# A change to a kernel

A Trainium2 kernel in raw Bass. Each change is traced through the code before it is run; then its result is given, and at the end why.

## The kernel

This version passes the check below. Parts that the changes do not touch are left out, as marked.

~~~python
from contextlib import ExitStack
import concourse.bass as bass
from concourse import mybir
P = 128
B, S, D, C = 4, 256, 256, 128
T = B * S
NT = T // P
KD = D // P
HALF = T // 2
TPH = HALF // P
LN_EPS = 1e-5
ROUND = 12582912.0
# ... lines 13 to 23 left out
class Steps:
    def __init__(self, eng, sem):
        self.eng, self.sem, self.n = eng, sem, 0
    def mark(self, ins):
        ins.then_inc(self.sem, 1)
        self.n += 1
    def settle(self):
        self.eng.wait_ge(self.sem, self.n)
# ... lines 32 to 34 left out
def build(nc, a, out):
    with ExitStack() as ctx:
        def sb(name, shape, dt=F32):
            return ctx.enter_context(nc.sbuf_tensor(name, shape, dt))
        s_out = ctx.enter_context(nc.semaphore("out_stored"))
        held = []
        def sem(name):
            held.append(nc.alloc_semaphore(name=name))
            return held[-1]
# ... lines 44 to 53 left out
        hT = sb("hT", [P, KD, T])
        ctxT = sb("ctxT", [P, T])
        yssm = sb("yssm", [P, KD, T])
        ident = sb("ident", [P, P])
        identb = sb("identb", [P, P], BF16)
        iota = sb("iota", [P, P])
        pcol = sb("pcol", [P, 1])
        cnt1 = sb("cnt1", [P, P])
        tri, ones = sb("tri", [P, P], BF16), sb("ones", [P, P], BF16)
        tg = sb("tg", [P, 8])
# ... lines 64 to 69 stand in the diff
        g8 = sb("g8", [P, 8])
        rt3, rt7 = sb("rt3", [P, KD, 16]), sb("rt7", [P, KD, 8])
        h_rows = nc.dram_tensor("h_rows", (T, D), F32).ap()
        y_rows = nc.dram_tensor("y_rows", (31 * P, D), F32).ap()
        bias3 = sb("bias3", [P, 16])
        WORDS_B = WORDS_C = 13056
        low = ExitStack()
        regB = low.enter_context(nc.sbuf_tensor("regB", [P, WORDS_B], F32))
        high = ExitStack()
        regC = high.enter_context(nc.sbuf_tensor("regC", [P, WORDS_C], F32, side="right"))
        class Arena:
            def __init__(self, *regs):
                self.regs = [[r, 0, r.shape[1]] for r in regs]
            def take(self, shape, dt=F32):
                n = 1
                for s in shape:
                    n *= s
                words = n if dt in (F32, I32, U32) else (n + 1) // 2
                words = (words + 7) // 8 * 8
                for r in self.regs:
                    if r[1] + words <= r[2]:
                        v = r[0][:, r[1]:r[1] + (n if dt in (F32, I32, U32) else n // 2)]
                        r[1] += words
                        break
                else:
                    raise ValueError(f"arena full for {shape}: {[(q[1], q[2]) for q in self.regs]}")
                if dt != F32:
                    v = v.bitcast(dt)
                if len(shape) > 1:
                    names = "abcde"[:len(shape)]
                    v = v.rearrange(f"p ({' '.join(names)}) -> p {' '.join(names)}",
                                    **{k: s for k, s in zip(names[1:], shape[1:])})
                return v
# ... lines 103 to 127 left out
        def turn_on_tensor(pe, src, bank0, s_src, src_at, s_turned, dst_psum=None, idn=None, after=None):
# ... lines 129 to 146 left out
        def load_packed(sp, s_pk):
            for i, nm in enumerate(("gate", "up", "down")):
                sp.dma_start(raw[i], a[f"L0_{nm}_pk"]).then_inc(s_pk[i], 16)
                for g in range(8):
                    sp.dma_start(scl[i][16 * g:16 * g + 16, :],
                                 a[f"L0_{nm}_sc"][g, :].partition_broadcast(16)).then_inc(s_pk[i], 16)
# ... lines 153 to 171 left out
        def stage0():
# ... lines 173 to 179 left out
            s_c, s_x, s_in = sem("s0_context"), sem("s0_x"), sem("s0_constants")
            s_var, s_sd, s_h = sem("s0_var"), sem("s0_sd"), sem("s0_h")
            s_proj, s_qk, s_en, s_mx = sem("s0_proj"), sem("s0_qk"), sem("s0_en"), sem("s0_mx")
            s_exp, s_att, s_hTp, s_hT = sem("s0_exp"), sem("s0_att"), sem("s0_hTp"), sem("s0_hT")
            s_pk = [sem(f"s0_pk{i}") for i in range(3)]
            s_aTp, s_aT, s_mix, s_v = sem("s0_aTp"), sem("s0_aT"), sem("s0_mix"), sem("s0_v")
            s_tg = sem("s0_gates")
            with nc.Block("stage0") as block:
                @block.sync
                def _(sp):
# ... lines 190 to 194 left out
                    sp.dma_start(g8[:, 0:4], a["g_xattn"].partition_broadcast(P)).then_inc(s_in, 16)
                    sp.dma_start(g8[:, 4:8], a["g_ffn"].partition_broadcast(P)).then_inc(s_in, 16)
                    load_packed(sp, s_pk)
                @block.scalar
                def _(act):
# ... lines 200 to 212 left out
                    for i in range(NT // 2):
                        act.wait_ge(s_hTp, i + 1)
                        nc.scalar.copy(hT[:, :, i * 2 * P:(i + 1) * 2 * P], turned(i)).then_inc(s_hT, 1)
# ... lines 216 to 243 left out
                def _(dve):
# ... lines 245 to 265 left out
                    for b in range(B):
# ... lines 267 to 269 left out
                                                       tg[:, 0:1], xb, ALU.mult, ALU.add)
                    dequant_on_vector(dve, v, dq, s_pk, range(2, 6))
        NST, DTR, TAPS = 16, 8, 4
        NBC = 2 * NST
        arS = Arena(regC)
# ... lines 275 to 280 stand in the diff
             0.0118477560374, -0.0067441046525, 0.00401169096238, -0.00325434358357, 0.00198669635839)
        LDEG = len(L) - 1
        def stage1():
            ar = Arena(regC[:, arS.regs[0][1]:])
            gel = ar.take([2, HALF])
            itm = ar.take([2, HALF])
            HB = B // 2
            RD = 6
            arB, arP = Arena(regB, ar.regs[0][0][:, ar.regs[0][1]:]), Arena(regB)
            dA = arB.take([RD, KD, HB, S])
            dBu, hs = arB.take([KD, HALF]), arB.take([KD, HALF])
            hc = arB.take([2, KD, HALF])
            LP = S + TAPS - 1
            xpad = arP.take([KD, B, LP])
            sA, sB = arP.take([T]), arP.take([T])
            zpos = arP.take([KD, T])
            bcf = arP.take([T])
            in_w = arB.take([KD * P])
            xp_w = arB.take([KD, 3 * NBC + DTR])
            dt_w = arB.take([D])
# ... lines 301 to 306 stand in the diff
                sem("s1_" + n) for n in ("brow", "crow", "bu", "dA", "ready", "scan", "hc", "y"))
# ... lines 308 to 314 stand in the diff
            unit_of = [SCAN0 + g * (LAST - SCAN0) // NGR for g in range(NGR)]
            def groups_at(u):
                return [g for g in range(NGR) if unit_of[g] == u]
            def half(v, k, hf):
                return v[:, k, hf * HALF:(hf + 1) * HALF]
            pair = ps[:, 6:8, :].rearrange("p b n -> p (b n)")
            with nc.Block("stage1") as block:
                @block.sync
                def _(sp):
# ... lines 324 to 329 stand in the diff
                        hf, n = divmod(g, NST)
                        if g == 0:
                            act.wait_ge(s_ready, 1)
                        if g >= RD:
                            act.wait_ge(s_scan, g - RD + 1)
                        for k in range(KD):
                            src = half(dt, k, hf).rearrange("p (b l) -> p b l", b=HB)[:, :, 1:S]
                            nc.scalar.activation(dA[:, g % RD, k, :, 1:S], src, ACT.Exp,
                                                 scale=alog[:, k, n:n + 1]).then_inc(s_dA, 1)
                    def step_exponent(k):
                        act.wait_ge(s_pre, k + 1)
                        w = (sA, sB)[k]
                        nc.scalar.activation(w, pair, ACT.Abs, bias=cw[:, k, TAPS + 1:TAPS + 2]).then_inc(s_e, 1)
                        act.wait_ge(s_e, k + 1)
                        nc.scalar.activation(dt[:, k, :], w, ACT.Exp, scale=-1.0).then_inc(s_dt, 1)
                    norm_on_scalar(act, s_var, s_sd)
                    for k in range(KD):
                        act.wait_ge(s_xi, k + 1)
                        nc.scalar.copy(xpad[:, k, :, TAPS - 1:LP], pair.rearrange("p (b l) -> p b l", b=B)).then_inc(s_xc, 1)
                    for i in range(NT // 2):
                        act.wait_ge(s_hTp, i + 1)
                        nc.scalar.copy(hT[:, :, i * 2 * P:(i + 1) * 2 * P], turned(2 + i)).then_inc(s_hT, 1)
# ... lines 352 to 355 left out
                    for u in range(0, NU, 2):
                        for w in (u, u + 1):
                            act.wait_ge(s_gu, w + 1)
                            if w >= 2:
                                act.wait_ge(s_itm, w - 1)
                            nc.scalar.activation(gel[:, w % 2, :], ps[:, 2 + 2 * (w % 2), :],
# ... lines 362 to 367 stand in the diff
                            due = [g for g in range(NGR) if unit_of[g] <= u + 3]
                            for g in due[issued:]:
                                decays(g)
                            issued = len(due)
                @block.tensor
                def _(pe):
                    def row(g, j):
                        hf, n = divmod(g, NST)
# ... lines 376 to 383 left out
                    def project_context(k):
                        if k >= 1:
                            pe.wait_ge(s_xc, k)
                        for hf in range(2):
                            m = nc.tensor.matmul(ps[:, 6 + hf, :], in_w[:, k * P:(k + 1) * P],
                                                 ctxT[:, hf * HALF:(hf + 1) * HALF], start=True, stop=True)
                        m.then_inc(s_xi, 1)
                    def project_bc():
                        pe.wait_ge(s_z, KD)
                        for hf in range(2):
                            for k in range(KD):
                                m = nc.tensor.matmul(ps[0:3 * NBC + DTR, 6 + hf, :], xp_w[:, k, :],
                                                     half(u_ssm, k, hf), start=k == 0, stop=k == KD - 1)
# ... lines 397 to 402 stand in the diff
                        for hf in range(2):
                            m = nc.tensor.matmul(ps[:, 6 + hf, :], dt_w[dtr, k * P:(k + 1) * P],
                                                 dtl[dtr, hf * HALF:(hf + 1) * HALF], start=True, stop=True)
                        m.then_inc(s_pre, 1)
                    pe.wait_ge(s_w, 96)
# ... lines 408 to 452 left out
                def _(dve):
# ... lines 454 to 473 left out
                    def split_rows_2():
# ... lines 475 to 479 left out
                        dve.sem_inc(s_bcs, 1)
                    def softplus(k, part):
# ... lines 482 to 489 left out
                            v.link(nc.vector.tensor_tensor(w, w, q, ALU.mult))
                        for c in {0: (8, ), 1: (7, 6, 5, 4), 2: (3, 2, 1)}[part]:
                            v.link(nc.vector.scalar_tensor_tensor(w, w, L[c], q, ALU.add, ALU.mult))
                        if part == 2:
                            v.link(nc.vector.scalar_tensor_tensor(w, w, L[0], t, ALU.add, ALU.mult))
# ... lines 495 to 500 stand in the diff
                    convolve(0)
                    convolve(1)
                    def add_half(hf):
                        dve.wait_ge(s_down, NHC * (hf + 1))
                        for i in range(2):
# ... lines 506 to 509 left out
                    def scan_group(g):
# ... lines 511 to 515 left out
                        dve.sem_inc(s_bu, 1)
# ... lines 517 to 521 left out
                        dve.sem_inc(s_scan, 1)
# ... lines 523 to 535 left out
                    for u in range(NU):
# ... lines 537 to 546 left out
                        elif u < SCAN0:
                            softplus(*divmod(u - SP, 3))
                            if u == SCAN0 - 1:
                                v.link(nc.vector.memset(dA[:, :, :, :, 0:1].rearrange("p a b c d -> p (a b c) d"), 0.0))
                                dve.sem_inc(s_ready, 1)
# ... lines 552 to 562 left out
                def _(pool):
                    for g in range(NGR):
# ... lines 565 to 571 left out
                        nc.gpsimd.dma_start(y, hc[:, g % 2], accum_op=ALU.add).then_inc(s_y, 16)
                    pool.wait_ge(s_y, 16 * NGR)
        QEPS, QMAX = 1e-6, 127.0
        def stage2():
# ... lines 576 to 594 left out
            (s_var, s_sd, s_h, s_hTp, s_hT, s_fs, s_v, s_am, s_s, s_xs, s_xsP, s_q, s_qP, s_qT, s_mm, s_rowP, s_row,
             s_gus, s_sil, s_am2, s_s2, s_as, s_asP, s_q2, s_q2P, s_q2T, s_mm2, s_row2P, s_row2, s_tokx, s_tokw, s_rec, s_sc) = (
                sem("s2_" + n) for n in ("var sd h hTp hT fs v am s xs xsP q qP qT mm rowP row gus sil am2 s2 as asP q2 "
# ... lines 598 to 604 left out
            with nc.Block("stage2") as block:
# ... lines 606 to 610 left out
                def _(act):
                    norm_on_scalar(act, s_var, s_sd)
                    for i in range(4):
                        act.wait_ge(s_hTp, i + 1)
                        nc.scalar.copy(hT[:, :, i * 2 * P:(i + 1) * 2 * P], turned(i)).then_inc(s_hT, 1)
                    act.wait_ge(s_am, 1)
                    nc.scalar.activation(am[:, 3, :], am[:, 2, :], ACT.Sqrt).then_inc(s_s, 1)
                    def scale_rows(r, src, tk, q):
                        act.wait_ge(s_rec, r + 1)
                        for t in range(NT // 2, NT):
                            nc.scalar.activation(q[:, t, :], src[:, t, :], ACT.Copy,
                                                 scale=tk[:, 2, t:t + 1]).then_inc(s_sc, 1)
                    for j in range(2):
                        scale_rows(j, feature_rows(j), tok[:, j], q1[:, j])
                    for j, dst in enumerate((xqT, wqT)):
                        for i in range(4):
                            act.wait_ge(s_qP, 4 * j + i + 1)
                            nc.scalar.copy(dst[:, :, i * 2 * P:(i + 1) * 2 * P], turned(4 * j + i, psb)).then_inc(s_qT, 1)
                        if j == 0:
                            act.wait_ge(s_rowP, 1)
                            nc.scalar.copy(rows[:, 0, :], ps[:, 0:2, :].rearrange("p b n -> p (b n)")).then_inc(s_row, 1)
# ... lines 632 to 637 left out
                    for j, dst in enumerate((aqT, dqT)):
                        act.wait_ge(s_q2P, j + 1)
                        nc.scalar.copy(dst, psb[:, 4 + j, 0:T]).then_inc(s_q2T, 1)
                        if j == 0:
                            act.wait_ge(s_row2P, 1)
                            nc.scalar.copy(rows[:, 1, :], ps[:, 6:8, :].rearrange("p b n -> p (b n)")).then_inc(s_row2, 1)
                @block.tensor
                def _(pe):
                    turn_on_tensor(pe, h, 0, s_h, lambda t: t + 1, s_hTp)
                    def turn_back(src, bank0, sem_src, at):
                        pe.wait_ge(sem_src, at)
# ... lines 649 to 703 left out
                def _(dve):
                    v = Steps(dve, s_v)
                    norm_on_vector(dve, v, s_var, s_sd, s_h)
                    def channel_scales(m, s_ready, s_root):
                        v.link(nc.vector.tensor_scalar(m[:, 0:2, :], m[:, 0:2, :], QEPS, None, ALU.max))
                        v.link(nc.vector.reciprocal(m[:, 1, :], m[:, 1, :]))
                        nc.vector.tensor_tensor(m[:, 2, :], m[:, 0, :], m[:, 1, :], ALU.mult).then_inc(s_ready, 1)
# ... lines 711 to 713 left out
                    def row_scales(tk, amax_src, s_ready=None):
# ... lines 715 to 717 left out
                        if s_ready is not None:
                            nc.vector.tensor_copy(tk[:, 0, :], tk[:, 1, :]).then_inc(s_ready, 1)
# ... lines 720 to 754 left out
                    dve.sem_inc(s_gus, 1)
# ... lines 756 to 761 left out
                    nc.vector.tensor_tensor(tiles(wd2, S), tiles(ctxT[:, :], S),
                                            am2[:, 2, :].unsqueeze(2).broadcast_to([P, B, S]), ALU.mult).then_inc(s_as, 1)
# ... lines 764 to 780 left out
        def stage6():
            ar = Arena(regC)
            sil, gated = ar.take([NT, D]), ar.take([NT, D])
            s_var, s_sd, s_h, s_sil, s_gt, s_gP, s_v = (sem("s6_" + n) for n in ("var sd h sil gt gP v").split())
# ... lines 785 to 825 left out
        def load_w3(sp):
# ... lines 827 to 833 left out
            sp.dma_start(bias3[:, :], a["L1_bias"].partition_broadcast(P)).then_inc(s_w3, 16)
# ... lines 835 to 851 left out
        def mx_limit(dst, tmp, am, s_done):
            nc.vector.tensor_tensor(dst, tmp, mx_wide(am, 2, tmp.shape[1]), ALU.min).then_inc(s_done, 1)
# ... lines 854 to 860 left out
        QW = 2 * FF * KD // NQ5
# ... lines 862 to 864 left out
        def quantize_w5(dve, v, u, raw5, wq5, tmp5, am5, s_wq):
            piece, step = divmod(u - 2, 2)
            if not 0 <= piece < NQ5:
                return
            part = lambda w: blocks(w.rearrange("p j n -> p (j n)")[:, piece * QW:(piece + 1) * QW])
# ... lines 870 to 894 left out
        def moe_stage(tag, E, NC, W, router, gate_col, s_weights, loads, ar, parts, sel_name,
# ... lines 896 to 905 left out
            if with_w5:
                raw5, wq5, tmp5, am5 = ar.take([2, KD * FF]), ar.take([2, KD * FF], BF16), ar.take([QW]), ar.take([3, QW // BLK])
                s_wq, s_wqT = sem(f"{tag}_wq"), sem(f"{tag}_wqT")
            (s_var, s_sd, s_h, s_hTp, s_hT, s_v, s_lg, s_ein, s_exp, s_comb, s_cTp, s_cT, s_gu, s_gel, s_itm, s_down,
             s_add, s_tw, s_hL, s_wH, s_wL, s_sl, s_sel, s_zero) = (sem(f"{tag}_" + n) for n in (
# ... lines 911 to 916 left out
            with nc.Block(tag) as block:
# ... lines 918 to 929 left out
                def _(act):
                    def high_part(u):
# ... lines 932 to 935 left out
                        nc.scalar.copy(wP[HI][:, u % RING, :], W[:, u % NC, :]).then_inc(s_wH, 1)
# ... lines 937 to 939 left out
                    for i in range(NT // 2):
                        act.wait_ge(s_hTp, i + 1)
                        nc.scalar.copy(hT[:, :, i * 2 * P:(i + 1) * 2 * P], turned(2 + i)).then_inc(s_hT, 1)
                    act.wait_ge(s_ein, 1)
                    if shared:
                        nc.scalar.activation(ex, lg, ACT.Exp).then_inc(s_exp, 1)
                    else:
                        nc.scalar.activation(col[:, 1, :], col[:, 0, :], ACT.Exp).then_inc(s_exp, 1)
# ... lines 948 to 955 left out
                    nc.scalar.copy(cS[0:KC, :], ps[0:KC, 6:8, :].rearrange("p b n -> p (b n)")).then_inc(s_cT, 1)
# ... lines 957 to 1109 left out
        def sparse_moe(tag, E, F, NB, W, WE, router, gate_col, s_weights, loads, ar, shared=False, bias=None,
# ... lines 1111 to 1115 left out
            NG, NY = 4, 4
# ... lines 1117 to 1142 left out
            if with_w5:
                raw5, wq5, tmp5, am5 = ar.take([2, KD * FF]), ar.take([2, KD * FF], BF16), ar.take([QW]), ar.take([3, QW // BLK])
                s_wq, s_wqT = sem(f"{tag}_wq"), sem(f"{tag}_wqT")
            NS = NT if shared else 0
            (s_var, s_sd, s_h, s_hTp, s_hT, s_v, s_lg, s_ein, s_exp, s_hrow, s_unit, s_both, s_rank, s_tokr, s_ohr, s_inv, s_eb, s_rid,
             s_xTp, s_xT, s_gu, s_sil, s_itm, s_iTp, s_iT, s_y, s_yo, s_x) = (sem(f"{tag}_" + n) for n in (
                 "var sd h hTp hT v lg ein exp hrow unit both rank tokr ohr inv eb rid "
                 "xTp xT gu sil itm iTp iT y yo x").split())
            s_got = [sem(f"{tag}_got{i}") for i in range(NG)]
            s_st = [sem(f"{tag}_stored{i}") for i in range(NY)]
            s_yk = [sem(f"{tag}_yk{i}") for i in range(NT)]
            over = lambda v: v.unsqueeze(2).broadcast_to([P, NT, E])
            xrows = out.rearrange("b (h p) d -> p (b h) d", p=P)
            with nc.Block(tag) as block:
# ... lines 1157 to 1174 left out
                def _(pool):
                    pool.wait_ge(s_hrow, 32)
                    pool.wait_ge(s_rid, 1)
                    for b in range(NB):
                        if b >= NG:
                            pool.wait_ge(s_xTp, b - NG + 1)
                        nc.gpsimd.indirect_dma_start(xg[:, b % NG, :], None, h_rows,
                                                     bass.IndirectOffsetOnAxis(rowid[:, b:b + 1], 0)).then_inc(s_got[b % NG], 16)
# ... lines 1183 to 1192 left out
                def _(act):
                    norm_on_scalar(act, s_var, s_sd)
                    for i in range(NT // 2):
                        act.wait_ge(s_hTp, i + 1)
                        nc.scalar.copy(hT[:, :, i * 2 * P:(i + 1) * 2 * P], turned(2 + i)).then_inc(s_hT, 1)
                    act.wait_ge(s_ein, 1)
                    if shared:
                        nc.scalar.activation(ex, lg, ACT.Exp).then_inc(s_exp, 1)
                    else:
                        nc.scalar.activation(col[:, 1, :], col[:, 0, :], ACT.Exp).then_inc(s_exp, 1)
# ... lines 1203 to 1223 left out
                def _(pe):
# ... lines 1225 to 1249 left out
                    def turn_rows(u):
                        pe.wait_ge(s_got[u % NG], 16 * (u // NG + 1))
# ... lines 1252 to 1287 left out
                    at = {}
# ... lines 1289 to 1430 left out
        NH, HD, NDCA = 16, 16, 16
        HPAD = 2 * HD
        SCALE4, EPS4 = HD ** -0.5, 1e-6
        NMAIN = S - NDCA
        VW = 2 * (HD + 1)
        HC, KS, KA = 64, 3 * HD, 3 * HD + 4
        HPB = P // HC
        NBLK = NH // HPB
        def stage4(k4T, q4T, regD):
            ar = Arena(regA, regD, regC)
            qpad, kpad = ar.take([2, 2, NH, HC]), ar.take([2, 2, NH, HC])
# ... lines 1442 to 1467 stand in the diff
            NHB = B * NH
            NSET, NVB = 2 + 8 + 4, 4
            TK, TQ, MAX0, TM = 0, 2, 4, 13
            def flat(v):
                return v.rearrange("p a b -> p (a b)")
            with nc.Block("stage4") as block:
                @block.sync
                def _(sp):
                    sp.dma_start(wkv, a["q4_wkv"]).then_inc(s_wk, 16)
                    sp.dma_start(wdca, a["q4_wdca"]).then_inc(s_wk, 16)
                    sp.dma_start(mask, a["q4_mask"]).then_inc(s_w, 16)
                    sp.dma_start(wq, a["q4_wq"]).then_inc(s_w, 16)
                    row = lambda nm: a[nm].partition_broadcast(P)
                    sp.dma_start(bkv[:, 0, :], row("q4_bkv")).then_inc(s_w, 16)
                    sp.dma_start(bkv[0:NMAIN - P, 1, :], a["q4_bkv"].partition_broadcast(NMAIN - P)).then_inc(s_w, 16)
                    sp.dma_start(bkv[NMAIN - P:P, 1, :], a["q4_bdca"].partition_broadcast(NDCA)).then_inc(s_w, 16)
                    sp.dma_start(bq, row("q4_bq")).then_inc(s_w, 16)
                    sp.dma_start(bo, row("q4_bo")).then_inc(s_w, 16)
                    sp.dma_start(qn, row("q4_qn")).then_inc(s_w, 16)
                    sp.dma_start(kn[:, 0], row("q4_kn")).then_inc(s_w, 16)
# ... lines 1488 to 1493 stand in the diff
                    nc.gpsimd.tensor_copy(ctxm[:, :, 0:NMAIN - P], c[:, :, 0:NMAIN - P]).then_inc(s_ctx, 1)
                    nc.gpsimd.memset(ctxm[:, :, NMAIN - P:P], 0.0).then_inc(s_ctx, 1)
                    nc.gpsimd.memset(ctxd[:, :, 0:NMAIN - P], 0.0).then_inc(s_ctx, 1)
                    nc.gpsimd.tensor_copy(ctxd[:, :, NMAIN - P:P], c[:, :, NMAIN - P:P]).then_inc(s_ctx, 1)
                    for v_ in (qpad, kpad):
# ... lines 1499 to 1511 left out
                    def add_biases(b):
                        for t in (2 * b, 2 * b + 1):
                            pool.wait_ge(s_kve, t + 1)
                            nc.gpsimd.tensor_tensor(kv[:, t, :], kv[:, t, :], bkv[:, t % 2, :], ALU.add).then_inc(s_kb, 1)
                        pool.wait_ge(s_qe, b + 1)
                        nc.gpsimd.tensor_tensor(q[:, 2 * b:2 * b + 2, :], q[:, 2 * b:2 * b + 2, :],
                                                bq.unsqueeze(1).broadcast_to([P, 2, D]), ALU.add).then_inc(s_kb, 1)
                    def place_values(b):
                        pool.wait_ge(s_kb, 3 * (b + 1))
                        for t in (2 * b, 2 * b + 1):
                            for j in range(2):
                                mk = mask[:, t % 2, j:j + 1]
                                src = kv[:, t, :].rearrange("p (g d) -> p g d", d=HPAD)[:, :, HD:HPAD]
                                c0 = j * (HD + 1)
                                nc.gpsimd.tensor_scalar(vaug[:, t, :, c0:c0 + HD], src, mk, None,
                                                        ALU.mult).then_inc(s_va, 1)
                    add_biases(0)
                    add_biases(1)
                    place_values(0)
                    add_biases(2)
# ... lines 1532 to 1537 stand in the diff
                    def keep_kv(t):
                        act.wait_ge(s_kv, t + 1)
                        nc.scalar.copy(kv[:, t, :], ps[:, t % 4, :]).then_inc(s_kve, 1)
                    def keep_q(b):
                        act.wait_ge(s_q, b + 1)
                        nc.scalar.copy(flat(q[:, 2 * b:2 * b + 2, :]), ps[:, 4 + b, :]).then_inc(s_qe, 1)
                    def squares(b):
                        act.wait_ge(s_sqi, 2 * b + 2)
                        for i, src in enumerate((kview, groups(q))):
                            nc.scalar.activation(sq[:, i, :].rearrange("p (g d) -> p g d", d=HD),
                                                 src[:, NG * b:NG * (b + 1), :], ACT.Square).then_inc(s_sq, 1)
                    def roots(b):
                        act.wait_ge(s_qv, b + 1)
                        nc.scalar.activation(dev[:, b], st[:, 0], ACT.Sqrt).then_inc(s_qs, 1)
                    keep_kv(0)
                    keep_kv(1)
                    for i in range(NT // 2):
                        act.wait_ge(s_hTp, i + 1)
                        nc.scalar.copy(hT[:, :, i * 2 * P:(i + 1) * 2 * P], turned(4 + i)).then_inc(s_hT, 1)
# ... lines 1557 to 1565 left out
                    def evacuate(b, i, hf):
                        act.wait_ge(s_T, 3 * b + i + 1)
                        if i == 0 and b >= 2:
                            act.wait_ge(s_pv, NH // 2 * (b - 1))
                        dst = (k4T, q4T, q4T)[i]
                        blks = slice(hf * NBLK // 2, (hf + 1) * NBLK // 2)
                        nc.scalar.copy(flat(dst[:, b % 2, blks]), flat(ps[:, 2 * hf:2 * hf + 2, :])).then_inc(s_Te, 1)
                    def exponent(n):
                        act.wait_ge(s_s2, n + 1)
                        if n >= 4:
                            act.wait_ge(s_pv, n // 2 - 1)
                        nc.scalar.activation(prob[:, n % 4, :], ps[:, 4 + n % 2, :], ACT.Exp, scale=SCALE4).then_inc(s_p, 1)
                    def evacuate_values(j):
                        act.wait_ge(s_pv, j + 1)
# ... lines 1580 to 1590 stand in the diff
                                if b + 1 < B and slot in (first, first + 1):
                                    evacuate(b + 1, i, slot - first)
                            if b == -1 and slot in (1, 14, 15):
                                squares(1 + max(0, slot - 13))
                                roots(1 + max(0, slot - 13))
                        if b == -1:
                            exponent(0)
                    for i in range(4):
                        act.wait_ge(s_oP, i + 1)
                        nc.scalar.copy(hT[:, :, i * 2 * P:(i + 1) * 2 * P], turned(i)).then_inc(s_oT, 1)
# ... lines 1601 to 1721 left out
                def _(dve):
# ... lines 1723 to 1728 left out
                    def center_heads(b):
                        dve.wait_ge(s_kb, 3 * (b + 1))
# ... lines 1731 to 1736 left out
                        for i, src in both(b):
                            nc.vector.tensor_tensor(src, src, wide(st[:, 2, i, :]), ALU.subtract).then_inc(s_sqi, 1)
                    def variances(b):
# ... lines 1740 to 1742 left out
                        if b >= 1:
                            dve.wait_ge(s_qs, b)
                        nc.vector.tensor_scalar(st[:, 0], st[:, 1], 1.0 / HD, EPS4, ALU.mult, ALU.add).then_inc(s_qv, 1)
                    def scale_heads(b):
                        dve.wait_ge(s_qs, b + 1)
# ... lines 1748 to 1761 left out
                    def pads(b, which):
                        for src, pad, lo, his, s_done in (
                                (kview, kpad, HD, (0, 2 * HD), s_kp), (groups(q), qpad, 2 * HD, (0, HD), s_qp))[which:which + 1]:
                            dst = pad[:, b % 2].rearrange("p t g d -> p (t g) d").bitcast(F32R)
# ... lines 1766 to 1771 left out
                    def maxima(b, g):
# ... lines 1773 to 1775 left out
                        dst = nm[:, b % 2, t, h0:h0 + 4, :].rearrange("p (c j) d -> p j c d", j=2)
# ... lines 1777 to 1779 left out
                    def place_maxima(b):
                        dve.wait_ge(s_mx, 16 * (b + 1))
                        dst = qpad[:, b % 2].rearrange("p t g d -> p (t g) d").bitcast(F32R)
                        src = nm[:, b % 2].rearrange("p t g d -> p (t g) d")
                        v.link(nc.vector.tensor_copy(dst[:, :, KS:KS + 2], src))
                        nc.vector.tensor_tensor(dst[:, :, KS + 2:KS + 4], src, dst[:, :, KS:KS + 2].bitcast(F32),
                                                ALU.subtract).then_inc(s_qm, 1)
                    def normalize(j):
                        b, pair = divmod(j, NH // 2)
                        dve.wait_ge(s_pt, j + 1)
                        pv = ps[:, 6 + j % 2, 0:4 * VW].rearrange("p (c d) -> p c d", d=HD + 1)
                        v.link(nc.vector.reciprocal(rz, pv[:, :, HD]))
                        v.link(nc.vector.tensor_tensor(part, pv[:, :, 0:HD], rz.unsqueeze(2).broadcast_to([P, 8, HD]),
                                                       ALU.mult))
# ... lines 1794 to 1799 stand in the diff
                    affine_heads(0)
                    pads(0, 0)
                    pads(0, 1)
                    for b in range(-1, B):
                        for slot in range(NH):
                            n = b * NH + slot
                            if n >= 2 and n % 2 == 0:
                                normalize(n // 2 - 1)
                            if b + 1 < B and MAX0 <= slot < MAX0 + 8:
# ... lines 1809 to 1814 stand in the diff
                            step = slot - (12 if b >= 0 else 2)
                            if b + 2 < B and step == 0:
                                scale_heads(b + 2)
                            if b + 2 < B and step == 1:
                                affine_heads(b + 2)
                            if b + 2 < B and step == 2 and b >= 0:
                                dve.wait_ge(s_T, 3 * (b + 1))
                            if b + 2 < B and step in ((2, 3) if b >= 0 else (1,)):
                                for which in ((step - 2,) if b >= 0 else (0, 1)):
# ... lines 1824 to 1831 left out
        def stage5():
# ... lines 1833 to 1845 left out
            (s_var, s_sd, s_h, s_var2, s_sd2, s_h2, s_b, s_v, s_hw, s_hb, s_ra, s_rs, s_q1, s_q1P, s_q1T, s_y1, s_y1b,
             s_g1, s_q2, s_q2P, s_q2T, s_y2, s_x) = (
                sem("s5_" + n) for n in ("var sd h var2 sd2 h2 b v hw hb ra rs q1 q1P q1T y1 y1b g1 q2 q2P q2T y2 x").split())
            with nc.Block("stage5") as block:
                @block.sync
                def _(sp):
                    for dst, nm in ((lnw, "L2_lnw"), (lnb, "L2_lnb"), (b1, "L2_b1"), (b2, "L2_b2")):
                        sp.dma_start(dst, a[nm].partition_broadcast(P)).then_inc(s_b, 16)
# ... lines 1854 to 1873 left out
                def _(act):
# ... lines 1875 to 1877 left out
                    for i in range(4):
                        act.wait_ge(s_q1P, i + 1)
                        nc.scalar.copy(q1T[:, :, i * 2 * P:(i + 1) * 2 * P], turned(4 + i, psb)).then_inc(s_q1T, 1)
# ... lines 1881 to 1972 left out
        def float32r_parts(tag, sel_columns):
            held_parts = ExitStack()
            def part(name, shape):
# ... lines 1976 to 1985 left out
        with (nc.sbuf_tensor("k4T", [P, 2, NBLK, S], F32R) as k4T,
              nc.sbuf_tensor("q4T", [P, 2, NBLK, S], F32R) as q4T,
              nc.sbuf_tensor("regD", [P, WORDS_B - 4 * NBLK * S], F32) as regD):
            stage4(k4T, q4T, regD)
        regB = low.enter_context(nc.sbuf_tensor("regB2", [P, WORDS_B], F32))
# ... lines 1991 to 2067 left out
~~~

## The check

Each version is built for the chip and then run in the instruction-level simulator with its race detector on. The run must end, and the outputs must be finite and agree with the reference within bounds. A version can fail by a data race, a semaphore race, a deadlock, NaN or inf, wrong values, a read of memory that it has not written, or a refusal by the build. The simulator fills memory that was never written with NaN and refuses most reads of bytes that still belong to an earlier tile.

## Change 1, to the kernel above

~~~diff
--- before.py
+++ after.py
@@ -64,6 +64,8 @@
         lnst = sb("lnst", [P, NT, 6])
         lnmv = sb("lnmv", [P, NT, 2])
         lnsd = sb("lnsd", [P, 2, NT])
+        dt_late, du_late = sb("dt_late", [P, KD, HALF]), sb("du_late", [P, KD, HALF])
+        alog_late = sb("alog_late", [P, KD, 16])
         W1q = sb("W1q", [P, KD, 4 * D], BF16)
         W2q = sb("W2q", [P, 4 * D // P, D], BF16)
         regA = sb("regA", [P, 12288])
@@ -275,6 +277,10 @@
         u_ssm, dt, du = arS.take([KD, T]), arS.take([KD, T]), arS.take([KD, T])
         cw = arS.take([KD, TAPS + 3])
         alog = arS.take([KD, NST])
+        bc_rows = nc.dram_tensor("bc_rows", (NBC, T), F32).ap()
+        LATE_AT = [[(0, 1, 2), (3, 5, 7), (9, 13, 15)]] * 3 + [[(3 * i, 3 * i + 1, 3 * i + 2) for i in range(5)]]
+        LATE = [tuple(16 * b + i for i in at) for b, heads in enumerate(LATE_AT) for at in heads]
+        NLATE = len(LATE)
         bcs = arS.take([T], BF16)
         selb = arS.take([NBC], BF16)
         L = (0.810930216216, -0.288527111915, 0.132609761683, -0.0676876229793, 0.0366112232653, -0.0205713852149,
@@ -301,6 +307,8 @@
             dtl = arB.take([T])
             bc1, bc2 = arB.take([T], BF16), arB.take([T], BF16)
             self_ = arB.take([NBC])
+            bc32 = arB.take([T])
+            s_bc32, s_bcd, s_late, s_softp = sem("s1_bc32"), sem("s1_bc_stored"), sem("s1_late"), sem("s1_softplus")
             s_var, s_sd, s_h, s_hTp, s_hT = (sem("s1_" + n) for n in ("var", "sd", "h", "hTp", "hT"))
             s_gu, s_gel, s_itm, s_down, s_add, s_v = (sem("s1_" + n) for n in ("gu", "gel", "itm", "down", "add", "v"))
             s_b, s_c, s_bu, s_dA, s_ready, s_scan, s_hc, s_y = (
@@ -308,7 +316,7 @@
             s_w, s_xi, s_xc, s_u, s_z, s_xp, s_bcs, s_pre, s_e, s_dt, s_max, s_A, s_skip = (
                 sem("m_" + n) for n in "w xi xc u z xp bcs pre e dt max A skip".split())
             NU = 2 * NHC
-            NGR = 2 * NST
+            NGR = 2 * NST - NLATE
             SP = 3
             SCAN0 = SP + 3 * KD
             LAST = NU - 2
@@ -324,6 +332,9 @@
                     for dst, nm in ((in_w, "m_in"), (cw, "m_cw"), (alog, "m_alog"), (xp_w, "m_xp"),
                                     (dt_w[3 * NBC:3 * NBC + DTR, :], "m_dtw"), (self_[0:3 * NBC, :], "m_sel")):
                         sp.dma_start(dst, a[nm]).then_inc(s_w, 16)
+                    sp.wait_ge(s_bc32, 1)
+                    sp.dma_start(bc_rows, bc32[0:NBC, :]).then_inc(s_bcd, 16)
+                    sp.wait_ge(s_bcd, 16)
                 @block.scalar
                 def _(act):
                     def decays(g):
@@ -362,6 +373,14 @@
                                                  ACT.Gelu_apprx_tanh).then_inc(s_gel, 1)
                         if u == 0:
                             nc.scalar.activation(alog, alog, ACT.Exp).then_inc(s_A, 1)
+                            act.wait_ge(s_bcs, 1)
+                            nc.scalar.copy(bc32[0:NBC, :], pair[0:NBC, :]).then_inc(s_bc32, 1)
+                        if u == SCAN0 + 1:
+                            act.wait_ge(s_softp, KD)
+                            for dst, src in ((dt_late, dt), (du_late, du)):
+                                nc.scalar.copy(dst[:, :, :], src[:, :, HALF:T]).then_inc(s_late, 1)
+                            act.wait_ge(s_ready, 1)
+                            nc.scalar.copy(alog_late[:, :, :], alog).then_inc(s_late, 1)
                         if u in (2, 4):
                             step_exponent(u // 2 - 1)
                         if u >= SCAN0 - 2:
@@ -397,6 +416,7 @@
                         m.then_inc(s_xp, 1)
                     def project_steps(k):
                         pe.wait_ge(s_bcs, 1)
+                        pe.wait_ge(s_bc32, 1)
                         if k >= 1:
                             pe.wait_ge(s_max, k)
                         dtr = slice(3 * NBC, 3 * NBC + DTR)
@@ -495,6 +515,7 @@
                             dve.wait_ge(s_max, k + 1)
                             v.link(nc.vector.tensor_tensor(t, w, zpos[:, k, :], ALU.add))
                             v.link(nc.vector.tensor_tensor(q, t, u_ssm[:, k, :], ALU.mult))
+                            dve.sem_inc(s_softp, 1)
                     v.mark(nc.vector.memset(xpad[:, :, :, 0:TAPS - 1], 0.0))
                     dve.wait_ge(s_w, 96)
                     v.link(nc.vector.tensor_copy(selb[0:3 * NBC, :], self_[0:3 * NBC, :]))
@@ -1442,26 +1463,34 @@
             kv = ar.take([NT, 2 * D])
             q = ar.take([NT, D])
             NG = 2 * NH
-            sq = ar.take([2, NG * HD])
+            late = ar.take([7 * T])
+            dAl = late[:, 0:2 * T].rearrange("p (r k b l) -> p r k b l", r=2, k=KD, b=2)
+            rows_l = late[:, 2 * T:4 * T].rearrange("p (r j n) -> p r j n", r=2, j=2)
+            dBl = late[:, 4 * T:5 * T].rearrange("p (k n) -> p k n", k=KD)
+            hcl = late[:, 5 * T:7 * T].rearrange("p (r k n) -> p r k n", r=2, k=KD)
+            early = Arena(late)
+            sq = early.take([2, NG * HD])
             vaug = ar.take([NT, NH, VW])
             prob = ar.take([4, 2 * S])
-            wq, wkv, wdca, wo = ar.take([KD, D]), ar.take([2 * D]), ar.take([2 * D]), ar.take([KD, D])
-            ctxm, ctxd = ar.take([B, P]), ar.take([B, P])
-            bkv = ar.take([2, 2 * D])
-            bq, bo = ar.take([D]), ar.take([D])
+            wq, wkv, wdca, wo = early.take([KD, D]), early.take([2 * D]), early.take([2 * D]), ar.take([KD, D])
+            ctxm, ctxd = early.take([B, P]), early.take([B, P])
+            bkv = early.take([2, 2 * D])
+            bq, bo = early.take([D]), ar.take([D])
             qn, kn = ar.take([2, HD]), ar.take([2, 2, HD])
             mask = ar.take([2, 2])
-            st = ar.take([3, 2, NG])
+            st = early.take([3, 2, NG])
             dev = ar.take([B, 2, NG])
             rz = ar.take([8])
             pvT = ar.take([2, 2 * S])
             nm = ar.take([2, 2, NH, 2])
             o = h
-            part = ar.take([8, HD])
+            part = cnt1[:, :].rearrange("p (c d) -> p c d", d=HD)
             (s_var, s_sd, s_h, s_hTp, s_hT, s_wk, s_w, s_v, s_q, s_qe, s_kv, s_kve, s_kb, s_qv, s_qs, s_sqi, s_sq, s_kp, s_qp, s_T, s_Te,
              s_s1, s_mx, s_qm, s_s2, s_p, s_pv, s_pe, s_pt, s_o, s_oP, s_oT, s_fin, s_ctx, s_va) = (
                 sem("s4_" + n) for n in ("var sd h hTp hT wk w v q qe kv kve kb qv qs sqi sq kp qp T Te s1 mx qm s2 p pv pe pt o oP oT "
                                          "fin ctx va").split())
+            s_lrow = [sem(f"s4_late_rows{i}") for i in range(2)]
+            s_ldA, s_lbu, s_lscan, s_lhc, s_ly, s_lzero = (sem("s4_late_" + n) for n in "dA bu scan hc y zero".split())
             groups = lambda w: w.rearrange("p t (g d) -> p (t g) d", d=HD)
             kview = kv.rearrange("p t (g d) -> p (t g) d", d=HPAD)[:, :, 0:HD]
             wide = lambda c: c.unsqueeze(2).broadcast_to([P, NG, HD])
@@ -1488,6 +1517,15 @@
                     sp.dma_start(kn[0:NMAIN - P, 1], a["q4_kn"].partition_broadcast(NMAIN - P)).then_inc(s_w, 16)
                     sp.dma_start(kn[NMAIN - P:P, 1], a["q4_kd"].partition_broadcast(NDCA)).then_inc(s_w, 16)
                     sp.dma_start(wo, a["q4_wo"]).then_inc(s_w, 16)
+                    sp.wait_ge(s_qs, B)
+                    sp.wait_ge(s_kb, 3 * B)
+                    for g in range(NLATE):
+                        n = NST - NLATE + g
+                        if g >= 2:
+                            sp.wait_ge(s_lhc, g - 1)
+                        for j in range(2):
+                            sp.dma_start(rows_l[:, g % 2, j, :], bc_rows[j * NST + n, HALF:T].partition_broadcast(P)
+                                         ).then_inc(s_lrow[g % 2], 16)
                 @block.gpsimd
                 def _(pool):
                     c = ctxT[:, :].rearrange("p (b two n) -> p b two n", two=2, n=P)[:, :, 1, :]
@@ -1532,6 +1570,14 @@
                     add_biases(3)
                     for b in range(1, B):
                         place_values(b)
+                    pool.wait_ge(s_qs, B)
+                    nc.gpsimd.memset(dAl[:, :, :, :, 0:1].rearrange("p r k b l -> p (r k b) l"), 0.0).then_inc(s_lzero, 1)
+                    for g in range(NLATE):
+                        pool.wait_ge(s_lhc, g + 1)
+                        if g >= 1:
+                            pool.wait_ge(s_ly, 16 * g)
+                        nc.gpsimd.dma_start(yssm[:, :, HALF:T], hcl[:, g % 2], accum_op=ALU.add).then_inc(s_ly, 16)
+                    pool.wait_ge(s_ly, 16 * NLATE)
                 @block.scalar
                 def _(act):
                     norm_on_scalar(act, s_var, s_sd)
@@ -1580,11 +1626,25 @@
                         if j >= 2:
                             act.wait_ge(s_pt, j - 1)
                         nc.scalar.copy(pvT[0:VW, j % 2, :], ps[0:VW, 6 + j % 2, :]).then_inc(s_pe, 1)
+                    def late_decays(g):
+                        n = NST - NLATE + g
+                        if g == 0:
+                            act.wait_ge(s_qs, B)
+                            act.wait_ge(s_kb, 3 * B)
+                        if g >= 2:
+                            act.wait_ge(s_lscan, g - 1)
+                        for k in range(KD):
+                            src = dt_late[:, k, :].rearrange("p (b l) -> p b l", b=2)[:, :, 1:S]
+                            nc.scalar.activation(dAl[:, g % 2, k, :, 1:S], src, ACT.Exp,
+                                                 scale=alog_late[:, k, n:n + 1]).then_inc(s_ldA, 1)
+                    decays_at = {max(0, at[0] - 4): g for g, at in enumerate(LATE)}
                     for b in range(-1, B):
                         for slot in range(NH):
                             n = b * NH + slot + 1
                             if 0 <= n < NHB and b >= 0:
                                 exponent(n)
+                            if b >= 0 and b * NH + slot in decays_at:
+                                late_decays(decays_at[b * NH + slot])
                             if n >= 2 and n % 2 == 0:
                                 evacuate_values(n // 2 - 1)
                             for i, first in enumerate((TK, TQ, TM)):
@@ -1794,6 +1854,27 @@
                         both = part.rearrange("p (h t c) d -> p h t c d", h=2, t=2)
                         dst = o[:, 2 * b:2 * b + 2, :].rearrange("p t (g d) -> p g t d", d=HD)[:, 2 * pair:2 * pair + 2]
                         nc.vector.tensor_tensor(dst, both[:, :, :, 0, :], both[:, :, :, 1, :], ALU.add).then_inc(s_o, 1)
+                    def late_step(g, step):
+                        wide = lambda j: rows_l[:, g % 2, j, :].unsqueeze(1).broadcast_to([P, KD, HALF])
+                        if step == 0:
+                            dve.wait_ge(s_lrow[g % 2], 32 * (g // 2 + 1))
+                            if g >= 1:
+                                dve.wait_ge(s_lscan, g)
+                            nc.vector.tensor_tensor(dBl, du_late[:, :, :], wide(0), ALU.mult).then_inc(s_lbu, 1)
+                        elif step == 1:
+                            dve.wait_ge(s_ldA, KD * (g + 1))
+                            dve.wait_ge(s_lzero, 1)
+                            dve.wait_ge(s_lbu, g + 1)
+                            if g >= 2:
+                                dve.wait_ge(s_ly, 16 * (g - 1))
+                            nc.vector.tensor_tensor_scan(hcl[:, g % 2].rearrange("p k n -> p (k n)"),
+                                                         dAl[:, g % 2].rearrange("p k b l -> p (k b l)"),
+                                                         dBl.rearrange("p k n -> p (k n)"), 0.0, ALU.mult,
+                                                         ALU.add).then_inc(s_lscan, 1)
+                        else:
+                            dve.wait_ge(s_lscan, g + 1)
+                            nc.vector.tensor_tensor(hcl[:, g % 2], hcl[:, g % 2], wide(1), ALU.mult).then_inc(s_lhc, 1)
+                    late_at = {head: (g, step) for g, at in enumerate(LATE) for step, head in enumerate(at)}
                     center_heads(0)
                     variances(0)
                     scale_heads(0)
@@ -1809,6 +1890,8 @@
                                 maxima(b + 1, slot - MAX0)
                                 if slot == MAX0 + 7:
                                     place_maxima(b + 1)
+                            if n in late_at:
+                                late_step(*late_at[n])
                             if b == -1 and slot in (0, 1, 12, 13, 14, 15):
                                 c = 1 + max(0, slot - 10) // 2
                                 (center_heads, variances)[slot % 2](c)
~~~

### Trace

1. Hunks in order.
- Globals: `dt_late`, `du_late` ([P, 2, 512] fp32) and `alog_late` ([P, 2, 16]), 8320 bytes more per partition.
- Before stage 1: DRAM `bc_rows` (32 x 1024), `LATE_AT`, `LATE`, `NLATE`.
- Stage 1 buffers: `bc32` and four semaphores. `NGR` becomes `2 * NST - NLATE`.
- Stage 1 sync: stores `bc32` to `bc_rows`.
- Stage 1 scalar: copies `pair` to `bc32` at u == 0; copies dt, du, alog at u == SCAN0 + 1.
- Stage 1 tensor: a wait on `s_bc32`. Stage 1 vector: increments `s_softp`.
- Stage 4 buffers: `late` (7168 words) overlaid by `early`; `part` moves to `cnt1`; eight new semaphores.
- Stage 4 sync: loads `rows_l`. Pool: memset of column 0 of `dAl`, accumulating DMAs into `yssm`.
- Stage 4 scalar: `late_decays`, `decays_at`. Vector: `late_step`, `late_at`, and the call.

2. Global space. The three new tensors cost 4096 + 4096 + 128 bytes. The total cannot be formed, because lines 44 to 53 and the allocations in them are left out. No finding.

3. Counts. `LATE_AT` holds three heads for b = 0, 1, 2 and five for b = 3, so `LATE` has 9 + 5 = 14 entries and `NLATE` = 14. `NGR` = 32 - 14 = 18: groups 0 to 15 are half 0, and 16 and 17 are half 1 with n = 0, 1. The late groups use `n = NST - NLATE + g`, which is 2 to 15. Every (half, n) appears exactly once.

4. Stage 1 arenas. regC before `ar`: 3 x 2048 + 16 + 32 + 512 + 16 = 6720 words. `gel` and `itm` add 2048, leaving 4288. In regB, 6144 + 1024 + 1024 + 2048 + 256 + 208 + 256 + 1024 + 512 + 512 + 32 = 13040, so `bc32` (1024) falls into the regC remainder and fits. That place is outside the `arP` overlay (7192 words of regB).

5. Stage 1 `pair` handling. Does the ACT copy read PSUM banks 6 and 7 while something else touches them? It waits `s_bcs >= 1`, which DVE increments at the end of `split_rows_2`, and PE writes those banks next in `project_steps` only after `pe.wait_ge(s_bc32, 1)`. Closed for the printed users. Whether DVE reaches `split_rows_2` without needing a later `gel` depends on lines 537 to 546, left out. The sync store waits `s_bc32` and its completion is waited at 16, the full DMA increment.

6. Copies of dt and du. SCAN0 = 3 + 6 = 9, and SCAN0 + 1 = 10 is even, so the step-2 loop reaches it. `s_softp >= 2` follows the last link of dt and du for both k. The increment comes from the sequencer, so does it signal completion? `v.link` is evidently marked and settled, but its body is left out; the earlier `dve.sem_inc(s_ready, 1)` follows a link in the same form. `s_ready` comes at DVE unit 8, before u = 10. No circular need is printed.

7. Stage 4 arena, first fit. regA (12288): qpad, kpad and kv, 4096 each, full. regD (4864): q 2048, prob 2048, wo 512, bo 256, exactly 4864. regC (13056): late 7168, vaug 4352, qn 32, kn 64, mask 8, dev 256, rz 8, pvT 1024, nm 128, total 13040. It fits. `early` holds sq 0-1023, wq 1024-1535, wkv 1536-2047, wdca to 2559, ctxm to 3071, ctxd to 3583, bkv to 4607, bq to 4863, st to 5055; all within 7168.

8. Overlay release. `rows_l` covers words 2048-4095, `dBl` 4096-5119, `hcl` 5120-7167. Sync waits `s_qs >= 4` and `s_kb >= 12`. The second means all bias additions are finished, after the evacuation of every projection, so the PE reads of wdca and ctxm are over. DVE writes `dBl` over st after waiting on the rows, which carries the same order. `variances` sits before `roots` through `s_qv`. Whether lines 1748 to 1761 read st or sq later is left out.

9. The pool memset writes column 0 for both slots after `s_qs >= 4`; the pool has also passed `s_kve >= 8` and `s_qe >= 4` in `add_biases`. It touches sq, wq and wkv, whose readers are finished. The DVE scan waits `s_lzero`. Closed.

10. `hcl` and the DMA. The pool waits `s_lhc >= g + 1` and then `s_ly >= 16 * g` before the next accumulate, so there is one read-modify-write of `yssm` in flight at a time, as the Trainium skill's DMA page demands for accumulating DMAs. The scan waits `s_ly >= 16 * (g - 1)` before reusing slot g % 2. Closed. The rows alternate two semaphores, 32 per use, and sync waits `s_lhc >= g - 1` before reuse. Closed.

11. `decays_at = {max(0, at[0] - 4): g for g, at in enumerate(LATE)}`. First heads are 0, 3, 9, 16, 19, 25, 32, 35, 41, 48, 51, 54, 57, 60. The keys are max(0, -4) = 0, max(0, -1) = 0, 5, 12, 15, 21, 28, 31, 37, 44, 47, 50, 53, 56. Do two groups share key 0? They do: g = 0 and g = 1. A dict comprehension keeps the last value, so `decays_at[0]` is 1 and there are 13 entries.

12. Is group 0 called anywhere else? The only call is `late_decays(decays_at[b * NH + slot])`. So `late_decays(0)` never runs. Its two activations are absent, and so is the guarded wait `if g == 0:` on `s_qs` and `s_kb`.

13. First trips. ACT at head 0 issues `late_decays(1)`: it writes slot 1 (words 1024-2047, old wq and wkv). Does the missing wait make a race? ACT has itself waited on all `s_kv` and `s_q` to evacuate the projections, so those PE reads are ordered; sq is not in slot 1. `s_ldA` = 2. DVE step 1 of g = 0 at head 1 waits `s_ldA >= 2`, passes, and scans slot 0, which holds the old squares in words 0-1023 with column 0 zeroed. These words were written, all 1024 of them, so the read is no read of unwritten memory; the group-0 term is wrong. It is probably finite, though a recurrence of large squares could grow.

14. Middle trips. Scan 1 at head 5 waits 4; `late_decays(2)` at head 5 waits `s_lscan >= 1`, already met, and raises it to 4. Scan 2 at 13 waits 6, given by `late_decays(3)` at 12, which waits `s_lscan >= 2`. Scan 8 at 45 waits 18, given by decays 9 at key 44, needing `s_lscan >= 8` (scan 7 at 37). Each scan lives on the following group's increments, so the run goes on.

15. Last trips. Scan 12 at head 48 + 10 = 58 waits 26; 13 calls x KD = 26, met by decays 13 (which needs `s_lscan >= 12`, scan 11 at 55). Scan 13 at head 61 waits `s_ldA >= 28`. No further increment exists. DVE stops there; `s_lhc` stays at 13, and the pool waits 14 for ever.

16. The certain fault on every schedule is the missing group 0: a final wait of 28 against 26. The wrong term in `yssm` comes earlier but is only seen in a compared output, and the run never reaches that. A growth to inf in scan 0, or a hidden reader of st or sq, would be an earlier fault but is only possible. The forecast is a hang in stage 4.

Verdict before the run: it deadlocks (chance of passing: 3 in 100).

### Result

The version produced NaN or inf.

~~~text
NonfiniteError: regC has 38400 nan elements, 29.296875%
~~~

## Trying a fix

Steps 11 to 13 found this fault. 38400 of 131072 elements is one 128 x 1024 output: scan 0 over old squares. That is 150 whole 256-word segments, as an overflow to inf, multiplied by column 0's zero, gives. Both groups at head 0 must run.

~~~diff
--- before.py
+++ after.py
@@ -1638,5 +1638,5 @@
                             nc.scalar.activation(dAl[:, g % 2, k, :, 1:S], src, ACT.Exp,
                                                  scale=alog_late[:, k, n:n + 1]).then_inc(s_ldA, 1)
-                    decays_at = {max(0, at[0] - 4): g for g, at in enumerate(LATE)}
+                    decays_at = [max(0, at[0] - 4) for at in LATE]
                     for b in range(-1, B):
                         for slot in range(NH):
@@ -1644,6 +1644,7 @@
                             if 0 <= n < NHB and b >= 0:
                                 exponent(n)
-                            if b >= 0 and b * NH + slot in decays_at:
-                                late_decays(decays_at[b * NH + slot])
+                            for g, head in enumerate(decays_at):
+                                if head == b * NH + slot:
+                                    late_decays(g)
                             if n >= 2 and n % 2 == 0:
                                 evacuate_values(n // 2 - 1)
~~~

Head 0 now issues `late_decays(0)` and then `late_decays(1)`, so `dAl` slot 0 holds decays before scan 0, the guarded waits return, and `s_ldA` ends at 14 x 2 = 28, as scan 13 needs. Group 2 at head 5 needs only scan 0, at head 1. No space changes. The remaining risk is a second fault that the NaN hid: a left-out reader of `st`, or of `yssm` during stage 4. That is less likely than a pass. Chance of passing: 83 in 100.

The patched version passed the check.

The pass confirms that issuing both groups at head 0 removes the failure; it does not show that squares overflowed in scan 0, and 38400 is also 300 x 128 (not run on a chip). The patch cures the fault: 14 calls give 28 increments, with no wait added and no overlap or part of the change given up. `late_at` is also a dict, but its 42 heads are distinct, so it needs no mending.

## Why change 1 failed

A dict keeps one value per key, and a counting wait does not tell which call raised the count. The first rule is Python's; the second is read off `dve.wait_ge(s_ldA, KD * (g + 1))`, which group 1's two increments meet on behalf of group 0.

Before the change, stage 1 took its groups from the list `due` and kept a count in `issued`, so two groups due at one time were both run. A chip would be harmed too, by wrong factors and then by the final wait that is never met (not run).

The trace in hindsight. Steps 11 and 12 found the real cause, and step 13 named the scan that consumes the bad slot. Step 13 then closed too softly: "It is probably finite, though a recurrence of large squares could grow." Step 16 ranked that as only possible and put the hang first.

A scan multiplies its state by each factor, so from a state near 1 an average log factor of about 0.35 (about 88.7 / 255) reaches the fp32 limit in one segment. The printed `ACT.Square`, the `memset` of column 0 and `tensor_tensor_scan` show that route to NaN, and that it comes at head 1, long before head 61. The sizes of the inputs are not printed, so certainty was not available, but the order of the two events called for weighing the early one more.

The hang of steps 14 to 16 recounts correctly (13 calls x 2 = 26, against 28), but the failing run did not get that far.

To carry over. When a schedule is a dict keyed by a clamped or shifted time, list the keys and look for duplicates. If a dropped producer's counting wait can be met by the next producer, follow the stale operand's values through the consumer before ranking a later hang first.
